# A change to a kernel

A Trainium2 kernel in Tile for eight cores. Each change is traced through the code before it is run; then its result is given, and at the end why.

## The inputs

From the reference program:

~~~python
kernel_name = 'mk_flamingo_gated_d1_seqx_r4_6d0349'
~~~

The reference program's inputs, by name, type and shape, before any split over the cores:

~~~text
x: bfloat16 [4, 512, 256]
ctx_1024: bfloat16 [4, 1024, 256]
g_xattn: bfloat16 [1]
g_ffn: bfloat16 [1]
L0_xattn_Wq: bfloat16 [256, 256]
L0_xattn_bq: bfloat16 [256]
L0_xattn_Wk: bfloat16 [256, 256]
L0_xattn_bk: bfloat16 [256]
L0_xattn_Wv: bfloat16 [256, 256]
L0_xattn_bv: bfloat16 [256]
L0_xattn_Wo: bfloat16 [256, 256]
L0_xattn_bo: bfloat16 [256]
L0_ffn_gate_w: bfloat16 [256, 8]
L0_ffn_gate_b: bfloat16 [8]
L0_ffn_sw1: bfloat16 [1, 256, 512]
L0_ffn_sb1: bfloat16 [1, 512]
L0_ffn_sw2: bfloat16 [1, 256, 256]
L0_ffn_sb2: bfloat16 [1, 256]
L0_ffn_rw1: bfloat16 [8, 256, 512]
L0_ffn_rb1: bfloat16 [8, 512]
L0_ffn_rw2: bfloat16 [8, 256, 256]
L0_ffn_rb2: bfloat16 [8, 256]
~~~

## The kernel

This version passes the check below.

~~~python
import numpy as np
import concourse.bass as bass
from concourse import mybir
from concourse.libnrt import (
    PhysicalAddress,
    get_dma_mask_from_physical,
    logical_to_physical_core_id,
)
BF = mybir.dt.bfloat16
FP = mybir.dt.float32
FR = mybir.dt.float32r
HF = mybir.dt.float16
AF = mybir.ActivationFunctionType
ALU = mybir.AluOpType
P = 128
NE = 9
def input_shard_spec():
    return {
        "x": (("core_a", "core_b"), "hbm", None),
        "ctx_1024": (("core_a", "core_b"), None, None),
    }
def kernel(tc, ins, outs):
    nc = tc.nc
    out = outs[0].rearrange("b s d -> (b s) d")
    with (
        tc.tile_pool(name="const", bufs=1) as cp,
        tc.tile_pool(name="work", bufs=2) as wp,
        tc.tile_pool(name="ptp", bufs=4) as ptp,
        tc.tile_pool(name="ps_o", bufs=1, space=bass.MemoryType.PSUM) as ps_o,
        tc.tile_pool(name="ps_w", bufs=3, space=bass.MemoryType.PSUM) as ps_w,
        tc.manual_schedule(),
    ):
        body(tc, nc, ins, out, cp, wp, ptp, ps_o, ps_w)
def body(tc, nc, ins, out, cp, wp, ptp, ps_o, ps_w):
    ps_s = None
    def bank(shape, dt=FP):
        return ps_w.tile(shape, dt, tag="w", name="w")
    def const(shape, dt, name):
        return cp.tile(shape, dt, name=name)
    row = lambda n: ins[n].rearrange("(a b) -> a b", a=1)
    half = lambda n: ins[n].rearrange("(c p) d -> p c d", p=P)
    x_sb = const([P, 2, 256], BF, "x_sb")
    wq = const([P, 2, 256], BF, "wq")
    wT = {n: const([P, 2, 256], BF, "wT_" + n) for n in ("Wk", "Wq", "Wv", "Wo")}
    ctxT = const([P, 2, 1024], BF, "ctxT")
    xs = ins["x"][0].rearrange("(h p) d -> p h d", p=P)
    ctx = ins["ctx_1024"][0]
    tload = nc.sync.dma_start_transpose
    nc.sync.dma_start(out=x_sb[:, 0, :], in_=xs[:, 0, :])
    nc.scalar.dma_start(out=wq[:], in_=half("L0_xattn_Wq"))
    tload(out=wT["Wk"][:], in_=ins["L0_xattn_Wk"][:, :])
    tload(out=ctxT[:, :, 0:256], in_=ctx[0:256, :])
    tload(out=wT["Wv"][:], in_=ins["L0_xattn_Wv"][:, :])
    tload(out=ctxT[:, :, 256:512], in_=ctx[256:512, :])
    tload(out=ctxT[:, :, 512:1024], in_=ctx[512:1024, :])
    nc.sync.dma_start(out=x_sb[:, 1, :], in_=xs[:, 1, :])
    tload(out=wT["Wo"][:], in_=ins["L0_xattn_Wo"][:, :])
    gts = const([P, 2], BF, "gts")
    nc.scalar.dma_start(out=gts[:, 0:1], in_=row("g_xattn").to_broadcast([P, 1]))
    nc.scalar.preload_act_table(AF.Exp)
    ident32 = const([P, P], FP, "ident32")
    ident = const([P, P], BF, "ident")
    identh = const([P, P], HF, "identh")
    hm8 = const([P, 8], FP, "hm8")
    hm = const([P, 4], FP, "hm")
    nc.gpsimd.memset(ident32[:], 1.0)
    nc.gpsimd.affine_select(out=ident32[:], in_=ident32[:], compare_op=ALU.is_equal, fill=0.0, base=0, pattern=[[-1, P]], channel_multiplier=1)
    idle = const([P, 512], BF, "idle")
    nc.vector.memset(idle[:], 0.0)
    brow = const([P, 4, 256], BF, "brow")
    nc.vector.memset(brow[:], 0.0)
    nc.gpsimd.dma_start(out=brow[0:1, 0, :], in_=row("L0_xattn_bq"))
    nc.gpsimd.dma_start(out=brow[0:1, 1, :], in_=row("L0_xattn_bv"))
    nc.gpsimd.memset(hm8[:], 1.0)
    nc.gpsimd.affine_select(out=hm8[:], in_=hm8[:], compare_op=ALU.is_ge, fill=0.0, base=0, pattern=[[-16, 8]], channel_multiplier=1)
    nc.gpsimd.affine_select(out=hm8[:], in_=hm8[:], compare_op=ALU.is_ge, fill=0.0, base=15, pattern=[[16, 8]], channel_multiplier=-1)
    mhalf = const([P, 1], FP, "mhalf")
    nc.vector.memset(mhalf[:], -0.5)
    ebase = const([P, 8], FP, "ebase")
    nc.vector.memset(ebase[:], float(np.e))
    nc.vector.tensor_copy(ident[:], ident32[:])
    nc.vector.tensor_copy(identh[:], ident32[:])
    V = const([P, 8, 16, 17], HF, "V")
    nc.vector.memset(V[:, :, :, 16:17], 1.0)
    b1_pad = const([P, 512], BF, "b1_pad")
    b2_pad = const([P, 256], BF, "b2_pad")
    nc.vector.memset(b1_pad[:], 0.0)
    nc.vector.memset(b2_pad[:], 0.0)
    one0 = lambda n: ident[:, 0:1].to_broadcast([P, n])
    one0h = lambda n: identh[:, 0:1].to_broadcast([P, n])
    b1r = const([P, NE, P], BF, "b1r")
    bot = const([P, 256], HF, "bot")
    cst = const([P, 256], FR, "cst")
    oneR = const([P, P], FR, "oneR")
    gatew = const([P, 2, 8], BF, "gatew")
    w1 = const([P, 2, NE, 512], BF, "w1")
    w2 = const([P, 2, NE, 256], BF, "w2")
    nc.sync.dma_start(out=brow[0:1, 2, :], in_=row("L0_xattn_bo"))
    nc.sync.dma_start(out=gts[:, 1:2], in_=row("g_ffn").to_broadcast([P, 1]))
    nc.sync.dma_start(out=brow[0:1, 3, 0:8], in_=row("L0_ffn_gate_b"))
    nc.sync.dma_start(out=gatew[:], in_=ins["L0_ffn_gate_w"].rearrange("(c p) e -> p c e", p=P))
    nc.sync.dma_start(out=b1_pad[0:8, :], in_=ins["L0_ffn_rb1"][:, :])
    nc.sync.dma_start(out=b1_pad[8:9, :], in_=ins["L0_ffn_sb1"][:, :])
    nc.sync.dma_start(out=b2_pad[0:8, :], in_=ins["L0_ffn_rb2"][:, :])
    nc.sync.dma_start(out=b2_pad[8:9, :], in_=ins["L0_ffn_sb2"][:, :])
    for c in range(2):
        nc.sync.dma_start(out=w1[:, c, 8, :], in_=ins["L0_ffn_sw1"][0][c * P:(c + 1) * P, :])
    for c in range(2):
        nc.sync.dma_start(out=w1[:, c, 0:8, :], in_=ins["L0_ffn_rw1"][:, c * P:(c + 1) * P, :].rearrange("e p f -> p e f"))
    for c in range(2):
        nc.sync.dma_start(out=w2[:, c, 8, :], in_=ins["L0_ffn_sw2"][0][c * P:(c + 1) * P, :])
        nc.sync.dma_start(out=w2[:, c, 0:8, :], in_=ins["L0_ffn_rw2"][:, c * P:(c + 1) * P, :].rearrange("e p f -> p e f"))
    def norm_a(src, safe=False):
        st = wp.tile([P, 6], FP, tag="st", name="st")
        mv = wp.tile([P, 2], FP, tag="mv", name="mv")
        ve = wp.tile([P, 1], FP, tag="ve", name="ve")
        rs = wp.tile([P, 1], FP, tag="rs", name="rs")
        nc.vector.bn_stats(st[:], src)
        nc.vector.bn_aggr(mv[:], st[:])
        nc.vector.tensor_scalar(ve[:], mv[:, 1:2], 1e-5, None, op0=ALU.add)
        if safe:
            nc.scalar.activation(rs[:], ve[:], AF.Sqrt)
            nc.vector.reciprocal(rs[:], rs[:])
        else:
            nc.gpsimd.tensor_tensor(rs[:], ve[:], mhalf[:], op=ALU.pow)
        return mv, rs
    def norm_b(src, dst, mr):
        nc.vector.tensor_scalar(dst, src, mr[0][:, 0:1], mr[1][:], op0=ALU.subtract, op1=ALU.mult)
    woR = wT["Wo"]
    KT = const([P, 2, 1024], HF, "KT")
    QX = const([P, 2, 4, P], HF, "QX")
    QX1 = const([P, 2, 8, P], HF, "QX1")
    xn = const([P, 2, 256], HF, "xn")
    xnT = const([P, 2, 2, P], HF, "xnT")
    def t_wq():
        pt = bank([P, 2, 256], BF)
        for o in range(2):
            for c in range(2):
                nc.tensor.transpose(pt[:, c, o * P:(o + 1) * P], wq[:, o, c * P:(c + 1) * P], ident[:])
        ac_copy(wT["Wq"][:], pt[:])
    Nx = {}
    def t_x(h):
        Nx[h] = norm_a(x_sb[:, h, :])
    def t_x1(h):
        norm_b(x_sb[:, h, :], xn[:, h, :], Nx[h])
    def t_x2(h):
        pt = bank([P, 2, P], HF)
        for c in range(2):
            nc.tensor.transpose(pt[:, c, :], xn[:, h, c * P:(c + 1) * P], identh[:])
        nc.vector.tensor_copy(xnT[:, h, :, :], pt[:])
    def proj_k(m, k0, k1, copy):
        n = (k1 - k0) * P
        pk = bank([P, n])
        for c in range(2):
            nc.tensor.matmul(pk[:], lhsT=wT["Wk"][:, c, m * P:(m + 1) * P], rhs=ctxT[:, c, k0 * P:k1 * P], start=c == 0, stop=c == 1)
        copy(KT[:, m, k0 * P:k1 * P], pk[:])
    Qp = {}
    def proj_q(m, hv, key=0):
        pq = Qp[m, hv, key] = bank([P, P])
        nc.tensor.matmul(pq[:], lhsT=brow[:, 0, m * P:(m + 1) * P], rhs=one0(P), start=True, stop=False)
        for c in range(2):
            nc.tensor.matmul(pq[:], lhsT=wT["Wq"][:, c, m * P:(m + 1) * P], rhs=xnT[:, hv, c, :], start=False, stop=c == 1)
    def expand_q(m, h0, h1, key=0):
        n = h1 - h0
        nc.vector.tensor_tensor(
            QX[:, m, h0:h1, :], Qp[m, 0, key][:].unsqueeze(1).to_broadcast([P, n, P]),
            hm[:, h0:h1].unsqueeze(2).to_broadcast([P, n, P]), op=ALU.mult)
    def expand_act(m, hs, key):
        for h in hs:
            nc.scalar.activation(QX[:, m, h, :], Qp[m, 0, key][:], AF.Copy, scale=hm[:, h:h + 1])
    def expand_q1(m):
        nc.vector.tensor_tensor(
            QX1[:, m, :, :], Qp[m, 1, 0][:].unsqueeze(1).to_broadcast([P, 8, P]),
            hm8[:].unsqueeze(2).to_broadcast([P, 8, P]), op=ALU.mult)
    def proj_v(kt):
        pv = bank([P, 256])
        for c in range(2):
            nc.tensor.matmul(pv[:], lhsT=ctxT[:, c, kt * P:(kt + 1) * P], rhs=wT["Wv"][:, c, :], start=c == 0, stop=c == 1)
        nc.vector.tensor_scalar(
            V[:, kt, :, 0:16], pv[:].rearrange("p (h d) -> p h d", d=16), tg[:, 0:1], None, op0=ALU.mult)
    def order(g):
        hv, r = divmod(g, 16)
        four, r = divmod(r, 8)
        m, i = divmod(r, 4)
        return hv, m, 4 * four + i
    Sb, Pb, Ob = {}, {}, {}
    def score(g):
        hv, m, kt = order(g)
        S = Sb[g] = ps_s.tile([P, 2, 4, P], FP, tag="S", name="S")
        for i in range(2):
            if 16 <= g <= 25:
                nc.tensor.matmul(S[:, i, :, :], lhsT=KT[:, m, kt * P:(kt + 1) * P], rhs=QX1[:, m, 4 * i:4 * i + 4, :], start=True, stop=True)
            else:
                r = slice(64 * i, 64 * i + 64)
                nc.tensor.matmul(S[:, i, :, :], lhsT=KT[r, m, kt * P:(kt + 1) * P], rhs=QX1[r, m, 4 * i:4 * i + 4, :] if hv else QX[r, m, :, :], start=True, stop=True, tile_position=(64 * i, 0))
    def expo(g):
        Pb[g] = ptp.tile([P, 8, P], BF, tag="pt", name="pt")
        nc.scalar.activation(Pb[g][:], Sb.pop(g)[:].rearrange("p a b q -> p (a b) q"), AF.Exp, scale=0.25)
    def pv(g):
        hv, m, kt = order(g)
        if g % 16 == 0:
            Ob[hv] = ps_o.tile([P, 16, 17], FP, tag="O", name="O")
        O, pt = Ob[hv], Pb.pop(g)
        for h in range(8):
            head = m * 8 + h
            nc.tensor.matmul(O[:, head, :], lhsT=pt[:, h, :], rhs=V[:, kt, head, :], start=g % 16 == 0 and h == 0, stop=kt == 7, skip_group_check=True)
    tg = const([P, 2], FP, "tg")
    D = [dict() for _ in range(2)]
    dv_copy = nc.vector.tensor_copy
    ac_copy = nc.scalar.copy
    b1c = const([P, 4, NE], FP, "b1c")
    bvB = const([P, 2, P], HF, "bvB")
    def bias_cols():
        pb = bank([P, 4, NE])
        for f in range(4):
            nc.tensor.matmul(pb[:, f, :], lhsT=b1_pad[:, f * P:(f + 1) * P], rhs=ident[:, 0:NE], start=True, stop=True)
        nc.vector.tensor_copy(b1c[:], pb[:])
        pv_ = bank([P, 2, P])
        for c in range(2):
            nc.tensor.matmul(pv_[:, c, :], lhsT=brow[:, 1, c * P:(c + 1) * P], rhs=one0(P), start=True, stop=True)
        nc.vector.tensor_scalar(bvB[:], pv_[:], tg[:, 0:1], None, op0=ALU.mult)
        nc.vector.tensor_scalar(bot[:], brow[:, 2, :], tg[:, 0:1], None, op0=ALU.mult)
    def out_bias():
        pc = bank([P, 256])
        nc.tensor.matmul(pc[:], lhsT=one0h(P), rhs=bot[:], start=True, stop=False)
        for c in range(2):
            nc.tensor.matmul(pc[:], lhsT=bvB[:, c, :], rhs=woR[:, c, :], start=False, stop=c == 1)
        nc.vector.tensor_copy(cst[:], pc[:])
        nc.vector.tensor_copy(oneR[:], ident32[:, 0:1].to_broadcast([P, P]))
    okt = const([P, 2, 16], BF, "okt")
    cnt = const([1, 1], mybir.dt.int32, "cnt")
    def check_a(hv):
        rc = D[hv]["rc"]
        lo = wp.tile([P, 16], BF, tag="lo", name="lo")
        hi = wp.tile([P, 16], BF, tag="hi", name="hi")
        nc.gpsimd.tensor_scalar(lo[:], rc[:], 1e-30, None, op0=ALU.is_ge)
        nc.gpsimd.tensor_scalar(hi[:], rc[:], 1e30, None, op0=ALU.is_le)
        nc.gpsimd.tensor_tensor(okt[:, hv, :], lo[:], hi[:], op=ALU.mult)
    def check_b():
        pk = bank([1, 32])
        nc.tensor.matmul(pk[:], lhsT=V[:, 0, 0, 16:17], rhs=okt[:].rearrange("p a h -> p (a h)"), start=True, stop=True)
        sm = wp.tile([1, 1], FP, tag="cn", name="cn")
        nc.vector.tensor_reduce(sm[:], pk[:], axis=mybir.AxisListType.X, op=ALU.add)
        nc.vector.tensor_copy(cnt[:], sm[:])
        nc.vector.tensor_scalar(pack[0:1, 512:513], sm[:], 4095.5, None, op0=ALU.is_lt)
    def out_a(hv):
        O = Ob[hv]
        rc = D[hv]["rc"] = wp.tile([P, 16], FP, tag="rc", name="rc")
        nc.vector.reciprocal(rc[:], O[:, :, 16])
        at = D[hv]["at"] = wp.tile([P, 16, 16], HF, tag="at", name="at")
        nc.vector.tensor_tensor(at[:], O[:, :, 0:16], rc[:].unsqueeze(2).to_broadcast([P, 16, 16]), op=ALU.mult)
    def out_b(hv, pa=None):
        pa = bank([P, 2, P], HF) if pa is None else pa
        for c in range(2):
            nc.tensor.transpose(pa[:, c, :], D[hv]["at"][:, 8 * c:8 * c + 8, :].rearrange("p h d -> p (h d)"), identh[:])
        aT = D[hv]["aT"] = wp.tile([P, 2, P], HF, tag="aT", name="aT")
        dv_copy(aT[:], pa[:])
    def out_c0(hv, po=None):
        po = D[hv]["po"] = bank([P, 256]) if po is None else po
        nc.tensor.matmul(po[:], lhsT=ident[:], rhs=x_sb[:, hv, :], start=True, stop=False)
        nc.tensor.matmul(po[:], lhsT=oneR[:], rhs=cst[:], start=False, stop=False)
    def out_c(hv):
        po = D[hv]["po"]
        for c in range(2):
            nc.tensor.matmul(po[:], lhsT=D[hv]["aT"][:, c, :], rhs=woR[:, c, :], start=False, stop=c == 1)
    def out_x(hv, copy):
        D[hv]["x1"] = wp.tile([P, 256], FP, tag="x1", name="x1")
        copy(D[hv]["x1"][:], D[hv]["po"][:])
    def out_n(hv, src="x1", safe=False):
        D[hv]["mr"] = norm_a(D[hv][src][:], safe)
    def out_c2(hv, src="x1"):
        xn2 = D[hv]["xn2"] = wp.tile([P, 256], FP, tag="xn2", name="xn2")
        norm_b(D[hv][src][:], xn2[:], D[hv]["mr"])
    def out_d(hv, names, copies, px=None):
        px = bank([P, 2, P]) if px is None else px
        for c in range(2):
            nc.tensor.transpose(px[:, c, :], D[hv]["xn2"][:, c * P:(c + 1) * P], ident32[:])
        for n, copy in zip(names, copies):
            D[hv][n] = wp.tile([P, 2, P], FR if n == "xR" else HF, tag=n, name=n)
            copy(D[hv][n][:], px[:])
    def gate_a(hv, safe=False, between=(), more=(), pre=None):
        xR = D[hv]["xR"]
        lg = bank([P, 8])
        nc.tensor.matmul(lg[:], lhsT=one0(P), rhs=brow[:, 3, 0:8], start=True, stop=False)
        for c in range(2):
            for f in between[2 * c:2 * c + 2]:
                f()
            nc.tensor.matmul(lg[:], lhsT=xR[:, c, :], rhs=gateR[:, c, :], start=False, stop=c == 1)
        if pre:
            pre()
        more = list(more)
        other = lambda: more.pop(0)() if more else None
        m8 = wp.tile([P, 8], FP, tag="m8", name="m8")
        nc.vector.max(m8[:], lg[:])
        other()
        ld = wp.tile([P, 8], FP, tag="ld", name="ld")
        nc.vector.tensor_scalar(ld[:], lg[:], m8[:, 0:1], None, op0=ALU.subtract)
        ex = wp.tile([P, 8], FP, tag="ex", name="ex")
        if safe:
            nc.scalar.activation(ex[:], ld[:], AF.Exp)
        elif hv:
            nc.scalar.activation(ex[:], ld[:], AF.Tanh, scale=0.5)
        else:
            nc.gpsimd.tensor_tensor(ex[:], ebase[:], ld[:], op=ALU.pow)
        mk = wp.tile([P, 8], FP, tag="mk", name="mk")
        ix = wp.tile([P, 8], mybir.dt.uint32, tag="ix", name="ix")
        nc.vector.max_index(ix[:], m8[:], lg[:])
        other()
        fx = wp.tile([P, 2], FP, tag="fx", name="fx")
        if hv and not safe:
            mj = wp.tile([P, 8], FP, tag="mj", name="mj")
            nc.gpsimd.tensor_copy(fx[:], ix[:, 0:2])
            nc.gpsimd.tensor_scalar(mk[:], iota8[:], fx[:, 0:1], None, op0=ALU.is_equal)
            nc.gpsimd.tensor_scalar(mj[:], iota8[:], fx[:, 1:2], None, op0=ALU.is_equal)
            nc.gpsimd.tensor_tensor(mk[:], mk[:], mj[:], op=ALU.add)
        else:
            nc.vector.tensor_copy(fx[:], ix[:, 0:2])
            nc.vector.tensor_scalar(mk[:], iota8[:], fx[:, 0:1], None, op0=ALU.is_equal)
            nc.vector.scalar_tensor_tensor(mk[:], iota8[:], fx[:, 1:2], mk[:], op0=ALU.is_equal, op1=ALU.add)
        while more:
            other()
        D[hv].update(ex=ex, mk=mk)
    def gate_b(hv, safe=False, more=()):
        ex, mk = D[hv]["ex"], D[hv]["mk"]
        more = list(more)
        other = lambda: more.pop(0)() if more else None
        if hv and not safe:
            de = wp.tile([P, 8], FP, tag="de", name="de")
            nc.vector.tensor_scalar(de[:], ex[:], -1.0, 1.0, op0=ALU.mult, op1=ALU.add)
            other()
            nc.vector.reciprocal(de[:], de[:])
            other()
            nc.vector.scalar_tensor_tensor(ex[:], ex[:], 1.0, de[:], op0=ALU.add, op1=ALU.mult)
            other()
        sm = wp.tile([P, 1], FP, tag="sm", name="sm")
        nc.vector.tensor_reduce(sm[:], ex[:], axis=mybir.AxisListType.X, op=ALU.add)
        other()
        rm = wp.tile([P, 1], FP, tag="rm", name="rm")
        nc.vector.reciprocal(rm[:], sm[:])
        other()
        cw = cws[hv]
        nc.vector.scalar_tensor_tensor(cw[:, 0:8], ex[:], rm[:], mk[:], op0=ALU.mult, op1=ALU.mult)
    def gate_c(hv, q):
        cw = cws[hv]
        if q == 0:
            D[hv]["cwB"] = wp.tile([P, 8, P], BF, tag="cwB", name="cwB")
        pb = bank([P, 4, P])
        for e in range(4):
            nc.tensor.matmul(pb[:, e, :], lhsT=cw[:, 4 * q + e:4 * q + e + 1].to_broadcast([P, P]), rhs=ident[:], start=True, stop=True)
        (ac_copy if hv else dv_copy)(D[hv]["cwB"][:, 4 * q:4 * q + 4, :], pb[:])
    def gate_d(hv):
        pw = bank([NE, P], BF)
        nc.tensor.transpose(pw[:], cws[hv][:], ident[:])
        nc.vector.tensor_copy(cwT[hv][0:NE, :], pw[:])
    cws = [const([P, NE], BF, "cw%d" % i) for i in range(2)]
    cwT = [const([P, P], BF, "cwT%d" % i) for i in range(2)]
    H = [const([P, NE, 2, P], BF, "H%d" % i) for i in range(2)]
    yo0 = const([P, 256], BF, "yo0")
    AB = {}
    def up_part(e, hv, lo, hi, bias):
        ab, x = AB[e, hv], D[hv]["xT"]
        if bias:
            nc.tensor.matmul(ab[:, lo:hi, :], lhsT=b1r[:, e, :], rhs=ident[:, lo:hi].unsqueeze(2).to_broadcast([P, hi - lo, P]), start=True, stop=False, skip_group_check=True)
        for f in range(lo, hi):
            for c in range(2):
                nc.tensor.matmul(ab[:, f, :], lhsT=w1[:, c, e, f * P:(f + 1) * P], rhs=x[:, c, :], start=not bias and c == 0, stop=c == 1, skip_group_check=True)
    def chunks(e, hv, ab):
        AB[e, hv] = ab
        return [lambda: up_part(e, hv, 0, 1, False), lambda: up_part(e, hv, 1, 2, False), lambda: up_part(e, hv, 2, 4, True)]
    def up_a(e, hv, ab=None, bias=True):
        AB[e, hv] = bank([P, 4, P]) if ab is None else ab
        up_part(e, hv, 0, 2, bias)
    def up_b(e, hv, bias=False):
        up_part(e, hv, 2, 4, bias)
    def up(e, hv, ab=None):
        AB[e, hv] = bank([P, 4, P]) if ab is None else ab
        up_part(e, hv, 0, 4, True)
    def act_0(e, hv):
        sg = D[hv]["sg", e] = wp.tile([P, 2, P], BF, tag="sg", name="sg")
        th = wp.tile([P, 2, P], BF, tag="th", name="th")
        nc.scalar.activation(th[:], AB[e, hv][:, 0:2, :], AF.Tanh, scale=0.5)
        nc.gpsimd.tensor_scalar(sg[:], th[:], 0.5, 0.5, op0=ALU.mult, op1=ALU.add)
    def act_1(e, hv):
        if e < 8:
            sg = D[hv]["sg", e]
            cb = D[hv]["cwB"][:, e:e + 1, :].to_broadcast([P, 2, P])
            nc.vector.tensor_tensor(sg[:], sg[:], cb, op=ALU.mult)
    def act_2(e, hv):
        ss = D[hv]["ss", e] = wp.tile([P, 2, P], BF, tag="ss", name="ss")
        nc.vector.tensor_tensor(ss[:], AB[e, hv][:, 0:2, :], D[hv]["sg", e][:], op=ALU.mult)
    def act_3(e, hv):
        value(e, hv, D[hv]["ss", e], False)
    def value(e, hv, by, biased):
        ab = AB.pop((e, hv))
        if biased:
            nc.vector.tensor_tensor(H[hv][:, e], ab[:, 2:4, :], by[:], op=ALU.mult)
        else:
            for f in range(2):
                nc.vector.scalar_tensor_tensor(H[hv][:, e, f, :], ab[:, 2 + f, :], b1c[:, 2 + f, e:e + 1], by[:, f, :], op0=ALU.add, op1=ALU.mult)
    def act_s(e, hv, n=2):
        ab = AB[e, hv]
        sg = D[hv]["sg", e] = wp.tile([P, 2, P], BF, tag="sgs", name="sg", bufs=9)
        if n == 0:
            nc.scalar.activation(sg[:], ab[:, 0:2, :], AF.Silu)
        for f in range(n):
            nc.scalar.activation(sg[:, f, :], ab[:, f, :], AF.Silu, bias=b1c[:, f, e:e + 1])
    def act_v(e, hv):
        sb = D[hv]["sb", e] = wp.tile([P, 2, P], BF, tag="sbs", name="sb", bufs=8)
        ac_copy(sb[:], AB.pop((e, hv))[:, 2:4, :])
    def act_hv(e, hv):
        nc.vector.tensor_tensor(H[hv][:, e], D[hv]["sb", e][:], D[hv]["sg", e][:], op=ALU.mult)
    def act_h(e, hv, biased=True):
        value(e, hv, D[hv]["sg", e], biased)
    def act_w(e, hv, eng=None):
        cb = D[hv]["cwB"][:, e:e + 1, :].to_broadcast([P, 2, P])
        (eng or nc.vector).tensor_tensor(H[hv][:, e], H[hv][:, e], cb, op=ALU.mult)
    def down(hv, es, last=False):
        y = D[hv]["y"]
        for e in es:
            for f in range(2):
                nc.tensor.matmul(y[:], lhsT=H[hv][:, e, f, :], rhs=w2[:, f, e, :], start=False, stop=last and e == es[-1] and f == 1)
    def down_start(hv):
        y = D[hv]["y"] = ps_o.tile([P, 256], FP, tag="O", name="y") if hv == 0 else bank([P, 256])
        nc.tensor.matmul(y[:], lhsT=cwT[hv][:], rhs=b2_pad[:], start=True, stop=False)
    def finish(hv, dst=None):
        dst = pack[:, 256 * hv:256 * hv + 256] if dst is None else dst
        nc.vector.scalar_tensor_tensor(dst, D[hv]["y"][:], tg[:, 1:2], D[hv]["x1"][:], op0=ALU.mult, op1=ALU.add)
    ps_cm = tc.tile_pool(name="ps_s", bufs=2, space=bass.MemoryType.PSUM)
    ps_s = ps_cm.__enter__()
    junk = ps_o.tile([P, 512], FP, tag="O", name="junk")
    for _ in range(5):
        nc.tensor.matmul(junk[:], lhsT=idle[:, 0:P], rhs=idle[:], start=True, stop=True)
    def keep_warm(n, k=1, t=None):
        t = bank([P, n]) if t is None else t
        for _ in range(k):
            nc.tensor.matmul(t[:, 0:n], lhsT=idle[:, 0:P], rhs=idle[:, 0:n], start=True, stop=True)
    t_x(0)
    nc.gpsimd.tensor_tensor(hm[:], hm8[:, 0:4], hm8[:, 4:8], op=ALU.add)
    t_wq()
    for _ in range(2):
        nc.tensor.matmul(junk[:], lhsT=idle[:, 0:P], rhs=idle[:], start=True, stop=True)
    t_x1(0)
    t_x2(0)
    proj_k(0, 0, 2, ac_copy)
    proj_q(0, 0)
    proj_q(0, 0, 1)
    expand_q(0, 0, 3)
    expand_act(0, (3,), 1)
    nc.scalar.activation(tg[:, 0:1], gts[:, 0:1], AF.Tanh)
    score(0)
    score(1)
    proj_k(0, 2, 4, dv_copy)
    proj_q(1, 0)
    proj_k(1, 0, 2, dv_copy)
    expand_q(1, 0, 4)
    gateR = const([P, 2, 8], FR, "gateR")
    iota8 = const([P, 8], FP, "iota8")
    for i in range(8):
        nc.gpsimd.memset(iota8[:, i:i + 1], float(i))
    nc.gpsimd.memset(b1r[:], 0.0)
    nc.sync.dma_start(out=b1r[0:4, 0:8, :], in_=ins["L0_ffn_rb1"].rearrange("e (f p) -> f e p", p=P))
    nc.sync.dma_start(out=b1r[0:4, 8, :], in_=ins["L0_ffn_sb1"][0].rearrange("(f p) -> f p", p=P))
    recv = [const([P, 8, 256], BF, "recv0"), const([P, 8, 514], BF, "recv1")]
    pack = const([P, 514], BF, "pack")
    nc.gpsimd.memset(recv[0][:], 0.0)
    nc.gpsimd.memset(pack[:, 512:514], 0.0)
    for hv in range(2):
        nc.gpsimd.memset(cwT[hv][:], 0.0)
        nc.gpsimd.memset(cws[hv][:, 8:9], 1.0)
    fill = {g: [] for g in range(33)}
    add = lambda g, f, *a, **k: fill[g].append(lambda: f(*a, **k))
    add(0, proj_v, 0)
    add(1, proj_v, 1)
    add(2, proj_k, 1, 2, 4, dv_copy)
    add(2, proj_v, 2)
    add(2, t_x, 1)
    add(4, nc.gpsimd.memset, recv[1][:], 0.0)
    add(3, proj_v, 3)
    add(4, proj_k, 0, 4, 6, dv_copy)
    add(4, t_x1, 1)
    add(5, proj_v, 4)
    add(6, proj_k, 0, 6, 8, dv_copy)
    add(6, t_x2, 1)
    add(7, proj_v, 5)
    add(8, proj_k, 1, 4, 6, dv_copy)
    add(9, proj_v, 6)
    add(10, proj_k, 1, 6, 8, dv_copy)
    add(11, proj_v, 7)
    add(11, proj_q, 0, 1)
    add(11, expand_q1, 0)
    add(12, proj_q, 1, 1)
    add(13, expand_q1, 1)
    add(11, lambda: nc.scalar.activation(tg[:, 1:2], gts[:, 1:2], AF.Tanh))
    add(14, bias_cols)
    add(15, out_bias)
    add(14, dv_copy, gateR[:], gatew[:])
    for g in range(12, 15):
        add(g, keep_warm, 256)
    add(16, out_a, 0)
    add(16, check_a, 0)
    add(17, out_c0, 0)
    add(17, out_b, 0)
    add(18, out_c, 0)
    add(18, out_x, 0, dv_copy)
    add(18, out_n, 0)
    add(20, out_c2, 0)
    add(21, out_d, 0, ("xR", "xT"), (dv_copy, dv_copy))
    add(22, gate_a, 0)
    add(23, up_a, 8, 0)
    add(24, up_b, 8, 0)
    add(24, gate_b, 0)
    add(25, act_0, 8, 0)
    add(25, up_a, 0, 0)
    add(25, up_b, 0, 0)
    add(25, act_2, 8, 0)
    add(25, act_3, 8, 0)
    add(25, gate_c, 0, 0)
    add(27, act_0, 0, 0)
    add(27, up_a, 1, 0, None, False)
    add(27, up_b, 1, 0, True)
    for f in (act_1, act_2, act_3):
        add(27, f, 0, 0)
    add(29, gate_c, 0, 1)
    add(29, gate_d, 0)
    late = {g: [] for g in range(32)}
    for g in range(31):
        late[g + 2 if g < 10 else 18 if g == 16 else g + 1].append(g)
    pair0 = 25
    for g in range(32):
        expo(g)
        if g < pair0:
            if g + 2 < min(32, pair0 + 1):
                score(g + 2)
            for k in late[g]:
                pv(k)
            for f in fill[g]:
                f()
        elif g % 2 and g < 31:
            score(g + 1)
            score(g + 2)
            for k in late[g] + [g]:
                pv(k)
            for f in fill[g - 1] * (g > pair0) + fill[g]:
                f()
    nc.scalar.preload_act_table(AF.Silu)
    ps_cm.__exit__(None, None, None)
    with tc.tile_pool(name="ps_t", bufs=4, space=bass.MemoryType.PSUM, reuse_waits="tile") as ps_t:
        def up_0(e, biased=True):
            up_a(e, 0, ps_t.tile([P, 4, P], FP, tag="t", name="t"), False)
            up_b(e, 0, biased)
        def up_1(e, ab=None, biased=False):
            up_a(e, 1, ps_t.tile([P, 4, P], FP, tag="t", name="t") if ab is None else ab, False)
            up_b(e, 1, biased)
            act_s(e, 1)
        def act_sv(e):
            act_s(e, 0)
            act_v(e, 0)
        def act_hw(e, eng=None):
            act_hv(e, 0)
            act_w(e, 0, eng)
        pv(30)
        up_0(2)
        pv(31)
        out_a(1)
        up_0(3, False)
        out_b(1, ps_t.tile([P, 2, P], HF, tag="t", name="pa"))
        act_sv(1)
        act_sv(2)
        out_c0(1, ps_t.tile([P, 256], FP, tag="t", name="po"))
        up_a(4, 0, bank([P, 4, P]), False)
        out_c(1)
        out_n(1, "po")
        up_b(4, 0, True)
        act_s(3, 0)
        out_x(1, ac_copy)
        act_sv(4)
        up_0(5)
        act_hw(1)
        act_hw(2, nc.gpsimd)
        out_c2(1, "po")
        act_h(3, 0, False)
        act_w(3, 0, nc.gpsimd)
        check_a(1)
        up_0(6)
        act_sv(5)
        down_start(0)
        down(0, [8, 0])
        out_d(1, ("xT", "xR"), (dv_copy, ac_copy))
        down(0, [1])
        up_0(7)
        def pre():
            act_sv(6)
            act_s(0, 1)
        gate_a(1, between=chunks(0, 1, ps_t.tile([P, 4, P], FP, tag="t", name="t")), pre=pre,
               more=[lambda: act_hv(4, 0), lambda: act_hv(5, 0)])
        for e in (4, 5):
            act_w(e, 0, nc.gpsimd)
        gate_b(1, more=[lambda: act_h(0, 1), lambda: act_hv(6, 0), lambda: act_w(6, 0)])
        up_1(1, None, True)
        act_sv(7)
        up_1(2, bank([P, 4, P]), True)
        act_h(1, 1)
        up_1(3, bank([P, 4, P]), True)
        act_h(2, 1)
        up_1(4)
        down(0, [2])
        gate_c(1, 0)
        act_h(3, 1)
        act_hv(7, 0)
        act_w(7, 0, nc.gpsimd)
        down(0, [3, 4])
        gate_c(1, 1)
        act_h(4, 1, False)
        gate_d(1)
        act_w(0, 1, nc.gpsimd)
        act_w(1, 1)
        down(0, [5, 6, 7], True)
        finish(0, yo0[:])
        up_1(5)
        act_w(2, 1, nc.gpsimd)
        check_b()
        up_1(6)
        act_h(5, 1, False)
        act_w(3, 1)
        down_start(1)
        up_1(7)
        act_w(4, 1, nc.gpsimd)
        act_h(6, 1, False)
        down(1, [0, 1, 2])
        act_w(5, 1)
        up_1(8)
        act_h(7, 1, False)
        act_w(6, 1, nc.gpsimd)
        act_w(7, 1)
        act_h(8, 1, False)
        down(1, [3, 4, 5, 7, 6, 8], True)
        ac_copy(pack[:, 0:256], yo0[:])
        inside = nc.values_load(cnt[0:1, 0:1], engines=[mybir.EngineType.PE, mybir.EngineType.Activation, mybir.EngineType.DVE], min_val=0, max_val=4096)
        finish(1)
        def again(hv):
            O = Ob[hv] = ps_o.tile([P, 16, 17], FP, tag="O", name="O")
            for head in range(16):
                m, b, h = head // 8, head // 4 % 2, head % 4
                r = slice(0, P) if hv else slice(64 * b, 64 * b + 64)
                q = QX1[:, m, head % 8, :] if hv else QX[r, m, h, :]
                mx = wp.tile([P, 2], FP, tag="mx", name="mx")
                S = []
                for i in range(2):
                    S.append(ps_t.tile([P, 512], FP, tag="t", name="S"))
                    nc.tensor.matmul(S[i][:], lhsT=q, rhs=KT[r, m, i * 512:(i + 1) * 512], start=True, stop=True, tile_position=(0 if hv else 64 * b, 0))
                    nc.vector.tensor_reduce(mx[:, i:i + 1], S[i][:], axis=mybir.AxisListType.X, op=ALU.max)
                nm = wp.tile([P, 1], FP, tag="nm", name="nm")
                nc.vector.tensor_scalar(nm[:], mx[:, 0:1], mx[:, 1:2], -0.25, op0=ALU.max, op1=ALU.mult)
                pq = wp.tile([P, 8, P], BF, tag="pq", name="pq")
                for i in range(2):
                    nc.scalar.activation(pq[:, 4 * i:4 * i + 4, :].rearrange("p k n -> p (k n)"), S[i][:], AF.Exp, bias=nm[:], scale=0.25)
                pp = bank([P, 8, P], BF)
                for k in range(8):
                    nc.tensor.transpose(pp[:, k, :], pq[:, k, :], ident[:])
                pT = wp.tile([P, 8, P], BF, tag="pT", name="pT")
                nc.vector.tensor_copy(pT[:], pp[:])
                for k in range(8):
                    nc.tensor.matmul(O[:, head, :], lhsT=pT[:, k, :], rhs=V[:, k, head, :], start=head == 0 and k == 0, stop=k == 7, skip_group_check=True)
            out_a(hv)
            out_b(hv)
            out_c0(hv)
            out_c(hv)
            out_x(hv, dv_copy)
            out_n(hv, safe=True)
            out_c2(hv)
            out_d(hv, ("xR", "xT"), (dv_copy, dv_copy))
            gate_a(hv, True)
            gate_b(hv, True)
            gate_c(hv, 0)
            gate_c(hv, 1)
            gate_d(hv)
            y = D[hv]["y"] = ps_o.tile([P, 256], FP, tag="O", name="y")
            nc.tensor.matmul(y[:], lhsT=cwT[hv][:], rhs=b2_pad[:], start=True, stop=False)
            for e in (8, 0, 1, 2, 3, 4, 5, 6, 7):
                up(e, hv)
                act_s(e, hv, 0)
                act_h(e, hv)
                if e < 8:
                    act_w(e, hv)
                down(hv, [e], e == 7)
            finish(hv)
        with tc.If(inside < 4096, preferred_fallthrough_block=False):
            for hv in range(2):
                again(hv)
    groups = [list(range(8))]
    with tc.collective(replica_groups=groups, shared_outs=[recv[0][:], recv[1][:]], sems=2) as cc:
        for arm in tc.SwitchCoreId([mybir.EngineType.Pool]):
            rank = arm.logical % 8
            base = arm.logical - rank
            root = logical_to_physical_core_id(base, arm.node_id_4)
            pa = PhysicalAddress.from_phys(root, node_id=arm.node_id_4)
            if not rank:
                cc.wait_entry_barrier(synchronizes=[recv[0][:], recv[1][:]])
            for i, src in enumerate((yo0, pack)):
                if rank:
                    cc.remote_dma(
                        recv[i][:, rank, :], src[:],
                        remote_sem=cc.sems[i], pid=pa.pnc, routing_id=pa.rid,
                        dma_engine_mask=get_dma_mask_from_physical(int(arm) % 128, root))
                else:
                    total = sum(
                        bin(get_dma_mask_from_physical(logical_to_physical_core_id(base + r, arm.node_id_4), root)).count("1")
                        for r in range(1, 8))
                    cc.wait_inc(cc.sems[i], total, acquire=[recv[i][:]])
    ov = out.rearrange("(r h p) d -> h p r d", r=8, h=2)
    nc.sync.dma_start(out=ov[0][:, 1:8, :], in_=recv[0][:, 1:8, :])
    for hv in range(2):
        nc.scalar.dma_start(out=ov[hv][:, 0, :], in_=pack[:, 256 * hv:256 * hv + 256])
    nc.sync.dma_start(out=ov[1][:, 1:8, :], in_=recv[1][:, 1:8, 256:512])
    redo = const([1, 1], mybir.dt.int32, "redo")
    rsum = const([1, 1], FP, "rsum")
    nc.vector.tensor_reduce(rsum[:], recv[1][0:1, 1:8, 512], axis=mybir.AxisListType.X, op=ALU.add)
    nc.vector.tensor_copy(redo[:], rsum[:])
    again0 = nc.values_load(redo[0:1, 0:1], engines=[mybir.EngineType.SP], min_val=0, max_val=7)
    with tc.If(again0 > 0):
        nc.sync.dma_start(out=ov[0][:, 1:8, :], in_=recv[1][:, 1:8, 0:256])
~~~

## The check

Each version is built for the chip and then run in the instruction-level simulator with its race detector on. The run must end, and the outputs must be finite and agree with the reference within bounds. A version can fail by a data race, a semaphore race, a deadlock, NaN or inf, wrong values, a read of memory that it has not written, or a refusal by the build. The simulator fills memory that was never written with NaN and refuses most reads of bytes that still belong to an earlier tile. Tile gives a tile its slot at its first write; tiles of one tag take their slots in the order in which the code first writes them, while other ready work may be reordered; a deadlock over slots is found when the kernel is built.

## Change 1, to the kernel above

~~~diff
--- before.py
+++ after.py
@@ -188,7 +188,7 @@
         hv, m, kt = order(g)
         S = Sb[g] = ps_s.tile([P, 2, 4, P], FP, tag="S", name="S")
         for i in range(2):
-            if 16 <= g <= 25:
+            if 16 <= g < 26:
                 nc.tensor.matmul(S[:, i, :, :], lhsT=KT[:, m, kt * P:(kt + 1) * P], rhs=QX1[:, m, 4 * i:4 * i + 4, :], start=True, stop=True)
             else:
                 r = slice(64 * i, 64 * i + 64)
@@ -470,32 +470,31 @@
     fill = {g: [] for g in range(33)}
     add = lambda g, f, *a, **k: fill[g].append(lambda: f(*a, **k))
     add(0, proj_v, 0)
-    add(1, proj_v, 1)
-    add(2, proj_k, 1, 2, 4, dv_copy)
-    add(2, proj_v, 2)
-    add(2, t_x, 1)
-    add(4, nc.gpsimd.memset, recv[1][:], 0.0)
-    add(3, proj_v, 3)
-    add(4, proj_k, 0, 4, 6, dv_copy)
-    add(4, t_x1, 1)
+    add(0, proj_v, 1)
+    add(1, proj_v, 2)
+    add(1, proj_v, 3)
+    add(1, t_x, 1)
+    add(3, proj_k, 1, 2, 4, dv_copy)
+    add(3, proj_k, 0, 4, 6, dv_copy)
+    add(3, t_x1, 1)
+    add(3, nc.gpsimd.memset, recv[1][:], 0.0)
+    add(5, proj_k, 0, 6, 8, dv_copy)
     add(5, proj_v, 4)
-    add(6, proj_k, 0, 6, 8, dv_copy)
-    add(6, t_x2, 1)
     add(7, proj_v, 5)
-    add(8, proj_k, 1, 4, 6, dv_copy)
-    add(9, proj_v, 6)
-    add(10, proj_k, 1, 6, 8, dv_copy)
-    add(11, proj_v, 7)
+    add(7, proj_v, 6)
+    add(7, t_x2, 1)
+    add(9, proj_k, 1, 4, 6, dv_copy)
+    add(9, proj_v, 7)
+    add(11, proj_k, 1, 6, 8, dv_copy)
     add(11, proj_q, 0, 1)
     add(11, expand_q1, 0)
-    add(12, proj_q, 1, 1)
+    add(13, proj_q, 1, 1)
     add(13, expand_q1, 1)
     add(11, lambda: nc.scalar.activation(tg[:, 1:2], gts[:, 1:2], AF.Tanh))
     add(14, bias_cols)
     add(15, out_bias)
     add(14, dv_copy, gateR[:], gatew[:])
-    for g in range(12, 15):
-        add(g, keep_warm, 256)
+    add(14, keep_warm, 256)
     add(16, out_a, 0)
     add(16, check_a, 0)
     add(17, out_c0, 0)
@@ -522,26 +521,26 @@
         add(27, f, 0, 0)
     add(29, gate_c, 0, 1)
     add(29, gate_d, 0)
+    paired = set(range(1, 14)) | set(range(26, 30))
     late = {g: [] for g in range(32)}
-    for g in range(31):
-        late[g + 2 if g < 10 else 18 if g == 16 else g + 1].append(g)
-    pair0 = 25
+    for g in range(14, 24):
+        late[18 if g == 16 else g + 1].append(g)
     for g in range(32):
         expo(g)
-        if g < pair0:
-            if g + 2 < min(32, pair0 + 1):
-                score(g + 2)
-            for k in late[g]:
-                pv(k)
-            for f in fill[g]:
-                f()
-        elif g % 2 and g < 31:
-            score(g + 1)
-            score(g + 2)
-            for k in late[g] + [g]:
-                pv(k)
-            for f in fill[g - 1] * (g > pair0) + fill[g]:
-                f()
+        if g in paired and not g % 2:
+            fill[g + 1][:0] = fill[g]
+            continue
+        if g % 2 and (g in paired or g == 25):
+            scores, pvs = (g + 1, g + 2), (g - 1, g)
+        else:
+            scores, pvs = (g + 2,) if g else (), late[g]
+        for k in scores:
+            if (k < 26 or g >= 25) and k < 32:
+                score(k)
+        for k in pvs:
+            pv(k)
+        for f in fill[g]:
+            f()
     nc.scalar.preload_act_table(AF.Silu)
     ps_cm.__exit__(None, None, None)
     with tc.tile_pool(name="ps_t", bufs=4, space=bass.MemoryType.PSUM, reuse_waits="tile") as ps_t:
~~~

### Trace

1. The diff, hunk by hunk.
 - `16 <= g <= 25` becomes `16 <= g < 26` in `score`.
 - The fill table moves `proj_v`, `proj_k`, `t_x`, `t_x1`, `t_x2`, `proj_q`, and the `recv[1]` memset between steps. These touch `KT`, `V`, `xn`, `xnT` and the PSUM tag "w" (3 slots). `keep_warm` goes from three calls to one.
 - `paired`, `late` and the main loop are rewritten. This affects the order of `score` (tag "S", 2 slots), `expo` (tag "pt", 4 slots) and `pv` (tag "O", 1 slot).

2. The condition in `score`. For integer g, both forms select 16 to 25, so the full-row and row-tiled sets are unchanged.

3. Parsing the new loop. In `scores, pvs = (g + 2,) if g else (), late[g]` the comma binds loosest, so the right side is the pair (`(g+2,)` or `()`, `late[g]`). At g=0, scores is `()` and pvs is `late[0]`, which is empty. `fill[0]` then runs, because 0 is not in `paired`.

4. Is every score issued exactly once? Scores 0 and 1 precede the loop.
 - Odd g from 1 to 13 issue (2,3), (4,5), up to (14,15). Even g from 2 to 12 `continue`.
 - g=14 issues 16, g=15 issues 17, and so on up to g=23 with 25.
 - g=24 offers 26, but `k < 26 or g >= 25` is false.
 - g=25 issues 26 and 27, g=27 issues 28 and 29, and g=29 issues 30 and 31.
 - g=30 and g=31 offer 32 and 33, which `k < 32` drops.
 The set is 0 to 31, each once.

5. Is every `pv` issued once, with its group's first one first?
 - Odd g from 1 to 13 issue pv 0 to 13.
 - `late` gives 14 at g=15, 15 at g=16, [16, 17] at g=18, 18 at g=19, up to 23 at g=24.
 - g=25 issues 24 and 25, g=27 issues 26 and 27, and g=29 issues 28 and 29.
 - The unchanged tail issues 30 and 31.
 `start=g % 16 == 0 and h == 0` falls on pv(0) and pv(16), which lead their groups. The Trainium skill says the first flagged matmul clears the written bits over the whole bank and the later ones then overwrite or add. One leading flag therefore serves all 16 heads.

6. Does `KT` exist before each moved score? `order` decides m and kt.
 - Scores 2 and 3 (m=0, kt 2,3) at g=1: `proj_k(0, 2, 4, dv_copy)` precedes the loop.
 - Scores 4 and 5 (m=1, kt 0,1) at g=3: `proj_k(1, 0, 2, ...)` and `expand_q(1, 0, 4)` precede it.
 - Scores 6 and 7 (m=1, kt 2,3) at g=5: `proj_k(1,2,4)` is in fill 3.
 - Scores 8 and 9 (m=0, kt 4,5) at g=7: fill 3.
 - Scores 10 and 11 (m=0, kt 6,7) at g=9: fill 5.
 - Scores 12 and 13 (m=1, kt 4,5) at g=11: fill 9.
 - Scores 14 and 15 (m=1, kt 6,7) at g=13: fill 11.
 Fill runs after that step's scores, and each producer sits at least one odd step earlier. No NaN source here.

7. Does `V` exist before each `pv`?
 - pv(0) and pv(1) at g=1 use kt 0,1, from fill 0.
 - pv(2) and pv(3) at g=3 use kt 2,3, from fill 1.
 - pv(4) to pv(7) use kt 0 to 3 again with m=1; `proj_v` writes all 16 heads.
 - pv(8) and pv(9) at g=9 use kt 4,5, from fills 5 and 7.
 - pv(10) and pv(11) at g=11 use kt 6,7, from fills 7 and 9.
 The gate `tg[:, 0:1]` is written by the Tanh before the loop, and column 16 of each head by the memset. All reads follow writes.

8. The second query half. `t_x(1)` is in fill 1, `t_x1(1)` in fill 3, `t_x2(1)` in fill 7, and `proj_q(0, 1)` with `expand_q1(0)` in fill 11. `proj_q(1, 1)` and `expand_q1(1)` are in fill 13, in that order. Score 16 at g=14 needs `QX1[:, 0]`, and score 20 at g=18 needs `QX1[:, 1]`. Both come later than their writers.

9. Do the merged even fills lose or invert work? `fill[g + 1][:0] = fill[g]` prepends. Fills 2 to 12 of even index are empty after the edit, as are 26 and 28. Fills 14 to 25 run in their own steps. Fills 27 and 29 run as before.

10. Can the S slots deadlock? A tile is 2*4*128*4 = 4096 bytes, two banks, and two tiles take four banks. At g=1 score 2 waits for `expo(0)` and score 3 for `expo(1)`; both were already issued to the scalar engine. At g=13 scores 14 and 15 wait for expo 12 and 13, also issued. At g=14 score 16 waits for expo 14, issued at the top of that step. At g=25 scores 26 and 27 wait for expo 24 and 25. No score waits on an exponential written later in the code.

11. The `pt` slots, four deep. expo(4) waits for pv(0), issued at g=1; expo(6) waits for pv(2), issued at g=3. The tightest place is g=18: expo 18 needs the slot of pv(14), issued at g=15, and expo 19 needs that of pv(15), issued at g=16. expo(20) needs pv(16), issued at g=18. At the end, expo 30 needs pv(26) and expo 31 needs pv(27), both issued at g=27. The chain always points backward.

12. The O slot. `junk` has no reader and precedes pv(0). Ob[0] is read by `out_a(0)` in fill 16, after pv(15) in that step. Ob[1] is first written by pv(16) at g=18, after that reader was issued. The slot order is intact.

13. The "w" slots, three deep. Every moved `proj_k`, `proj_v` and `t_x2` emits its copy right after its matmuls. `proj_q(1, 1)` is now followed immediately by its expansion, so its bank is not held across other allocations. In fill 3, `t_x1(1)` on the vector engine waits for the Pool `pow` of `t_x(1)`, issued in fill 1. That `pow` waits only on earlier vector work and the x load. The single `keep_warm` tile has no reader. No cycle.

14. Do row-tiled scores collide in PSUM? The Trainium skill warns that different row tiles must not write one bank at once. `S[:, 0]` is 512 fp32, one whole bank, and `S[:, 1]` is the next. Adjacent pairs use four distinct banks, and a bank is rewritten only after the exponential that reads both halves. The full-row to row-tiled switch stays at 25 to 26, also separated by exponentials.

15. The `recv[1]` memset goes from fill 4 to fill 3, after `recv` is created and long before the entry barrier with `synchronizes=[recv[0][:], recv[1][:]]`. No other writer lies between.

16. Weighing. No operand changes, so legality and space stay. The riskiest new access is pv(11) at g=11 reading `V` for kt 7, closed by `add(9, proj_v, 7)`; beside it is score 14 at g=13, closed by `add(11, proj_k, 1, 6, 8, dv_copy)`. The sums are the same terms with a changed accumulation order at most. The forecast is that the version passes.

Verdict before the run: it passes the check (chance of passing: 92 in 100).

### Result

The version passed the check.

## Why change 1 passed

A near version read memory that it had not written, or went out of bounds:

~~~text
concourse.bass_interp.WorkerFailure: Worker process crashed during simulation: 1 (exit code 1), 2 (exit code 1), 3 (exit code 1), 4 (exit code 1), 5 (exit code 1), 6 (exit code 1), 7 (exit code 1), 8 (exit code 1)
Worker 1 raised RuntimeError: Attempt to read data for sbuf tensor V_152 (id: 23) accessed memory that's partially uninitialized
(The other workers' errors are in this exception's `raised`, and on stderr.)
~~~

From that version to this one:

~~~diff
--- before.py
+++ after.py
@@ -522,5 +522,5 @@
     add(29, gate_c, 0, 1)
     add(29, gate_d, 0)
-    paired = set(range(14)) | set(range(26, 30))
+    paired = set(range(1, 14)) | set(range(26, 30))
     late = {g: [] for g in range(32)}
     for g in range(14, 24):
@@ -534,5 +534,5 @@
             scores, pvs = (g + 1, g + 2), (g - 1, g)
         else:
-            scores, pvs = (g + 2,), late[g]
+            scores, pvs = (g + 2,) if g else (), late[g]
         for k in scores:
             if (k < 26 or g >= 25) and k < 32:
~~~

The place most easily broken is the first weighted sum. At g=1 the new loop sets `pvs` to (0, 1), so pv(0) and pv(1) read `V` for kt 0 and 1. The main loop runs `pv(k)` before `for f in fill[g]`, so `proj_v(0)` and `proj_v(1)` must be issued in an earlier step. `add(0, proj_v, 0)` and `add(0, proj_v, 1)` put them in `fill[0]`.

With `paired = set(range(1, 14)) | ...`, g=0 is not deferred. It takes the `else` branch, issues no score, and runs `fill[0]` at once.

In the near version `set(range(14))` holds 0. Then `fill[g + 1][:0] = fill[g]` moves both projections to the front of `fill[1]` and `continue` skips the rest of step 0 after `expo(0)`. At g=1 the two sums come before the projections in the code, so no earlier write of columns 0 to 15 exists for the reads to depend on. The message names `V_152` as "partially uninitialized". That fits: `nc.vector.memset(V[:, :, :, 16:17], 1.0)` had written column 16 only. The message does not name the instruction; pv(0) is likely.

The second hunk goes with the first: `(g + 2,) if g else ()` keeps score(2) from being issued at both g=0 and g=1. The deciding rule, write before first read in code order, comes from the code and the message.

The trace in hindsight. The forecast was right. Step 7 decided it: "pv(0) and pv(1) at g=1 use kt 0,1, from fill 0", resting on step 3's reading that `fill[0]` runs at g=0.

Step 11 is false in "The tightest place is g=18": expo(18) waits for pv(14), issued at g=15, three steps back. The tightest is expo(20), waiting for pv(16), issued at g=18, two steps back. The chain still points backward.

Step 16 is false in "The riskiest new access is pv(11)": its producer is two steps earlier, in fill 9, while pv(0) and pv(1) at g=1 follow theirs in fill 0 by one step, and the near version failed on `V`.

The pass settles the slot questions of steps 10 to 13 for the build and the simulator; step 14's bank question on the chip was not run.

To carry over. When a software-pipelined loop is regrouped into pairs, run its first trip by hand: check that deferred filler work which produces an operand is still issued before the first consumer in the merged step.
